# Attention stage: deeper probability ring, scoring and masking carried across pair boundaries, new evacuation points, and on-array masking in the fallback run

A Trainium2 kernel in raw Bass, reviewed for correctness before it was run.

## The reference

~~~python
import numpy as np
import jax
import jax.numpy as jnp
def _softmax(x, axis=-1):
    return jax.nn.softmax(x, axis=axis)
def _gelu(x):
    return jax.nn.gelu(x, approximate=True)
def _silu(x):
    return jax.nn.silu(x)
def _sigmoid(x):
    return jax.nn.sigmoid(x)
def _layernorm(x, axis=-1, eps=1e-05):
    m = jnp.mean(x, axis=axis, keepdims=True)
    v = jnp.var(x, axis=axis, keepdims=True)
    return (x - m) / jnp.sqrt(v + eps)
def _scatter_add(tgt, idx, src, axis=0):
    return tgt.at[idx].add(src)
def _segment_sum(src, seg, n):
    return jax.ops.segment_sum(src, seg, n)
kernel_name = 'mk_seq_preln_d1_jaxref_r4_aff5db'
def setup_inputs(seed: int=0):
    np.random.seed(seed)
    _w = jnp.asarray
    def _L0_attn_setup():
        import jax, jax.numpy as jnp
        import numpy as np
        WINDOW = 16
        B, S, E, H = (2, 512, 256, 16)
        HD = E // H
        def _blocked_mask(seq_len: int) -> jnp.ndarray:
            i = jnp.arange(seq_len)[:, None]
            j = jnp.arange(seq_len)[None, :]
            return (j <= i) & (j >= i - WINDOW)
        key = jax.random.key(seed)
        k1, k2, k3, k4, k5, k6 = jax.random.split(key, 6)
        input_embeddings = jax.random.normal(k1, (B, S, E), dtype=jnp.float32)
        token_ids = jax.random.randint(k2, (B, S), 0, 8000, dtype=jnp.int64)
        in_proj_weight = jax.random.normal(k3, (3 * E, E), dtype=jnp.float32) * 0.02
        in_proj_bias = jax.random.normal(k4, (3 * E,), dtype=jnp.float32) * 0.02
        out_proj_weight = jax.random.normal(k5, (E, E), dtype=jnp.float32) * 0.02
        out_proj_bias = jax.random.normal(k6, (E,), dtype=jnp.float32) * 0.02
        return {'input_embeddings': input_embeddings, 'token_ids': token_ids, 'in_proj_weight': in_proj_weight, 'in_proj_bias': in_proj_bias, 'out_proj_weight': out_proj_weight, 'out_proj_bias': out_proj_bias}
    _L0_attn_in = _L0_attn_setup()
    def _L0_ffn_setup():
        import jax, jax.numpy as jnp
        import numpy as np
        D_MODEL = 256
        key = jax.random.key(seed)
        k_x, k_w, k_a1, k_a2 = jax.random.split(key, 4)
        x = jax.random.normal(k_x, (4, 512, D_MODEL), dtype=jnp.float32)
        weight = jax.random.normal(k_w, (D_MODEL, D_MODEL), dtype=jnp.float32) * 0.02
        aux_weight1 = jax.random.normal(k_a1, (D_MODEL, D_MODEL), dtype=jnp.float32) * 0.02
        aux_weight2 = jax.random.normal(k_a2, (D_MODEL, D_MODEL), dtype=jnp.float32) * 0.02
        bias = jnp.zeros((D_MODEL,), dtype=jnp.float32)
        return {'x': x, 'weight': weight, 'aux_weight1': aux_weight1, 'aux_weight2': aux_weight2, 'bias': bias}
    _L0_ffn_in = _L0_ffn_setup()
    _d = {'L0_attn_input_embeddings': _L0_attn_in['input_embeddings'], 'L0_attn_token_ids': _L0_attn_in['token_ids'], 'L0_attn_in_proj_weight': _L0_attn_in['in_proj_weight'], 'L0_attn_in_proj_bias': _L0_attn_in['in_proj_bias'], 'L0_attn_out_proj_weight': _L0_attn_in['out_proj_weight'], 'L0_attn_out_proj_bias': _L0_attn_in['out_proj_bias'], 'L0_ffn_weight': _L0_ffn_in['weight'], 'L0_ffn_aux_weight1': _L0_ffn_in['aux_weight1'], 'L0_ffn_aux_weight2': _L0_ffn_in['aux_weight2'], 'L0_ffn_bias': _L0_ffn_in['bias']}
    _x0 = _d['L0_attn_input_embeddings']
    _d['L0_attn_input_embeddings'] = jax.random.normal(jax.random.fold_in(jax.random.key(seed), 1), (4, 2048, 256), dtype=_x0.dtype)
    del _x0
    return _d
def reference(L0_attn_input_embeddings, L0_attn_token_ids, L0_attn_in_proj_weight, L0_attn_in_proj_bias, L0_attn_out_proj_weight, L0_attn_out_proj_bias, L0_ffn_weight, L0_ffn_aux_weight1, L0_ffn_aux_weight2, L0_ffn_bias):
    def _L0_attn_ref(input_embeddings, token_ids, in_proj_weight, in_proj_bias, out_proj_weight, out_proj_bias):
        import jax, jax.numpy as jnp
        import numpy as np
        WINDOW = 16
        B, S, E, H = (2, 512, 256, 16)
        HD = E // H
        def _blocked_mask(seq_len: int) -> jnp.ndarray:
            i = jnp.arange(seq_len)[:, None]
            j = jnp.arange(seq_len)[None, :]
            return (j <= i) & (j >= i - WINDOW)
        x = input_embeddings
        b, s, e = x.shape
        qkv = jnp.einsum('bse,fe->bsf', x, in_proj_weight) + in_proj_bias
        q, k, v = jnp.split(qkv, 3, axis=-1)
        q = q.reshape(b, s, H, HD).transpose(0, 2, 1, 3)
        k = k.reshape(b, s, H, HD).transpose(0, 2, 1, 3)
        v = v.reshape(b, s, H, HD).transpose(0, 2, 1, 3)
        scale = 1.0 / jnp.sqrt(jnp.asarray(HD, dtype=x.dtype))
        scores = jnp.einsum('bhqd,bhkd->bhqk', q * scale, k)
        blocked = _blocked_mask(s)
        scores = jnp.where(blocked[None, None, :, :], -jnp.inf, scores)
        attn = jax.nn.softmax(scores, axis=-1)
        ctx = jnp.einsum('bhqk,bhkd->bhqd', attn, v)
        ctx = ctx.transpose(0, 2, 1, 3).reshape(b, s, e)
        out = jnp.einsum('bse,fe->bsf', ctx, out_proj_weight) + out_proj_bias
        return out
    def _L0_ffn_ref(x, weight, aux_weight1, aux_weight2, bias):
        import jax, jax.numpy as jnp
        import numpy as np
        D_MODEL = 256
        h = jnp.einsum('btc,cd->btd', x, weight)
        h = jnp.einsum('btc,cd->btd', h, aux_weight1)
        h = jnp.einsum('btc,cd->btd', h, aux_weight2)
        return jnp.tanh(h + bias)
    x = L0_attn_input_embeddings
    x = x + _L0_attn_ref(_layernorm(x, axis=-1), L0_attn_token_ids, L0_attn_in_proj_weight, L0_attn_in_proj_bias, L0_attn_out_proj_weight, L0_attn_out_proj_bias)
    x = x + _L0_ffn_ref(_layernorm(x, axis=-1), L0_ffn_weight, L0_ffn_aux_weight1, L0_ffn_aux_weight2, L0_ffn_bias)
    return x
_drawn_inputs = setup_inputs
def setup_inputs(seed=0):
    import zlib
    import numpy as np
    out = dict(_drawn_inputs(seed))
    spreads = {'L0_ffn_bias': (0.0, 2.0)}
    factors = {'L0_attn_in_proj_weight': 8.0,
     'L0_attn_in_proj_bias': 8.0,
     'L0_attn_out_proj_weight': 8.0,
     'L0_attn_out_proj_bias': 12.593,
     'L0_ffn_weight': 8.0,
     'L0_ffn_aux_weight1': 8.0,
     'L0_ffn_aux_weight2': 8.0}
    for name, (base, spread) in spreads.items():
        noise = np.random.default_rng([zlib.crc32(name.encode()), seed]).standard_normal(out[name].shape)
        drawn = base * np.exp(spread * noise) if base else spread * noise
        out[name] = jnp.asarray(drawn.astype(out[name].dtype))
    for name, factor in factors.items():
        out[name] = (out[name] * factor).astype(out[name].dtype)
    return out
~~~

## The kernel before

This version passed the check below.

Parts that the change does not touch are left out, as marked.

~~~python
from contextlib import ExitStack
import concourse.bass as bass
from concourse import mybir
F32 = mybir.dt.float32
BF16 = mybir.dt.bfloat16
I32 = mybir.dt.int32
ALU = mybir.AluOpType
ACT = mybir.ActivationFunctionType
AX = mybir.AxisListType
P = 128
BATCH, SEQ, EMB, HEADS = 4, 2048, 256, 16
HD = EMB // HEADS
WINDOW = 16
EPS = 1e-5
CHUNK = 512
CPB = SEQ // CHUNK
NCH = BATCH * CPB
TPC = CHUNK // P
HALVES = EMB // P
KBS = SEQ // P
HG = 4
PAIRS = BATCH * HALVES
PARTS = 3
Q_ROWS = (0, 0, 1, 0, 2, 1)
K_ROWS = (0, 1, 0, 2, 0, 1)
DOT = len(Q_ROWS) * HD
CONTRACT = DOT + PARTS
BAND = P + WINDOW
LEAST_SUM = 1e-26
SUM_FLOOR = 1e-30
MARGIN = 1.02
NEG = -3.0e38
def carry(eng, passed):
    eng.sem_inc(passed, 1)
def bass_preln_layer(nc, x, w_qkv_t, b_qk, b_v, w_o_t, b_o, w1_t, a1_t, a2, b_f, out):
    q_parts = nc.dram_tensor("q_parts", (PAIRS, PARTS, P, SEQ), BF16, kind="Internal").ap()
    k_parts = nc.dram_tensor("k_parts", (PAIRS, PARTS, P, SEQ), BF16, kind="Internal").ap()
    guards = nc.dram_tensor("guards", (PAIRS, PARTS, HEADS // HALVES, SEQ), BF16, kind="Internal").ap()
    v_ones = nc.dram_tensor("v_ones", (PAIRS, 2, P, KBS, HG * 2 * HD), F32, kind="Internal").ap()
    context = nc.dram_tensor("context", (PAIRS, P, SEQ), F32, kind="Internal").ap()
    with ExitStack() as ctx:
        def sb(name, shape, dt=F32):
            return ctx.enter_context(nc.sbuf_tensor(name, shape, dt))
# ... lines 44 to 56 left out
def project(nc, keep, x, w_qkv_t, b_qk, b_v, w_o_t, b_o, w1_t, a1_t, a2, b_f,
            q_parts, k_parts, guards, v_ones):
    with ExitStack() as ctx:
        def sb(name, shape, dt=F32):
            return ctx.enter_context(nc.sbuf_tensor(name, shape, dt))
        def bank(name, shape):
            return ctx.enter_context(nc.psum_tensor(name, shape, F32))
        def sem(name):
            return ctx.enter_context(nc.semaphore(name))
# ... lines 66 to 125 left out
        WEIGHTS = 9
        x_tiles = x.rearrange("(c t p) e -> c p t e", t=TPC, p=P)
        block = ctx.enter_context(nc.Block())
        def over_chunks(eng, step):
            with eng.Fori(0, BATCH - 1) as b:
                for cc in range(CPB):
# ... lines 132 to 137 left out
        def _(sp):
# ... lines 139 to 143 left out
            for dst, src in ((bias_v, b_v), (keep["bias_o"], b_o), (keep["bias_f"], b_f)):
                sp.dma_start(dst[:], src.partition_broadcast(P)).then_inc(weights_in, 16)
            def store(c, b, cc, more):
                par = cc % 2
                last_two = isinstance(b, int) and cc >= CPB - 2
# ... lines 149 to 179 left out
        def _(pool):
            pool.memset(ident[:], 0.0).then_inc(consts, 1)
            pool.memset(head_of[:], 1.0).then_inc(consts, 1)
            pool.memset(keep["minus_half"][:], -0.5).then_inc(consts, 1)
            pool.memset(keep["eps"][:], EPS).then_inc(consts, 1)
            pool.memset(guard[:], 0.0).then_inc(consts, 1)
            pool.memset(vaug[:], 1.0).then_inc(consts, 1)
            pool.wait_ge(consts, 6)
            pool.affine_select(out=ident[:], in_=ident[:], compare_op=ALU.not_equal, fill=1.0, base=0,
                               pattern=[[-1, P]], channel_multiplier=1).then_inc(consts, 1)
            pool.affine_select(out=head_of[:], in_=head_of[:], compare_op=ALU.is_ge, fill=0.0, base=0,
                               pattern=[[P, HALVES], [-HD, HEADS]], channel_multiplier=1).then_inc(consts, 1)
            pool.wait_ge(consts, 8)
            pool.affine_select(out=head_of[:], in_=head_of[:], compare_op=ALU.is_ge, fill=0.0, base=HD - 1,
                               pattern=[[-P, HALVES], [HD, HEADS]], channel_multiplier=-1).then_inc(consts, 1)
            def rsqrt(c):
                pool.wait_ge(stats_done, c + 1)
                pool.tensor_tensor(var_eps[:], mean_var[:, :, 1], keep["eps"][:], ALU.add).then_inc(eps_added, 1)
                pool.wait_ge(eps_added, c + 1)
                pool.tensor_tensor(rstd[:], var_eps[:], keep["minus_half"][:], ALU.pow).then_inc(rstd_done, 1)
            with pool.Fori(0, NCH) as c:
                rsqrt(c)
        @block.vector
        def _(dve):
            dve.sem_inc(low_done, 4)
            dve.sem_inc(v_copied, TPC)
            def normalise_a(c, b, cc):
# ... lines 207 to 212 left out
                for t in range(TPC):
                    last = dve.bn_aggr(mean_var[:, t], stats[:, t])
                last.then_inc(stats_done, 1)
            def normalise_b(c, b, cc):
                par = cc % 2
# ... lines 218 to 220 left out
                for t in range(TPC):
                    last = dve.tensor_scalar(xn[:, t], xin[:, par, t], mean_var[:, t, 0:1], rstd[:, t:t + 1],
                                             ALU.subtract, ALU.mult)
                last.then_inc(xn_done, 1)
            def split(c, b, cc, j):
                par = cc % 2
                dve.wait_ge(qk_copied, c * 4 + j + 1)
                dve.tensor_tensor(rest[:, j], qk_f[:, j], parts[:, par, j, 0], ALU.subtract).then_inc(rest_done, 1)
                dve.wait_ge(rest_done, c * 4 + j + 1)
                dve.tensor_copy(parts[:, par, j, 1], rest[:, j]).then_inc(mid_done, 1)
                dve.wait_ge(mid_done, c * 4 + j + 1)
                dve.tensor_tensor(parts[:, par, j, 2], rest[:, j], parts[:, par, j, 1],
                                  ALU.subtract).then_inc(low_done, 1)
            def step(c, b, cc, more):
                par = cc % 2
                dve.wait_ge(parts_out[par], uses(b, cc) * 64)
# ... lines 237 to 245 left out
                for t in range(TPC):
                    dve.wait_ge(v_ready, c * TPC + 2 * (t // 2) + 2)
                    dve.tensor_tensor(
                        vaug[:, par, :, t, :, 0:HD],
                        ps_v[:, t].rearrange("p (g h d) -> p g h d", g=HALVES * 2, h=HG),
                        bias_v[:].rearrange("p (g h d) -> p g h d", g=HALVES * 2, h=HG),
                        ALU.add).then_inc(v_copied, 1)
                dve.wait_ge(norms_ready, c + 1)
                if cc == 0:
                    dve.wait_ge(bound_done, b)
                dve.tensor_copy(q_sq[:, cc * CHUNK:(cc + 1) * CHUNK], ps_norm[0:HEADS]).then_inc(norms_copied, 1)
                dve.tensor_reduce(k_sq[:, cc:cc + 1], ps_norm[32:32 + HEADS], AX.X, ALU.max).then_inc(norms_copied, 1)
                if cc == CPB - 1:
                    dve.wait_ge(norms_copied, c * 2 + 2)
                    dve.tensor_reduce(k_max[:], k_sq[:], AX.X, ALU.max).then_inc(k_max_done, 1)
                    dve.wait_ge(bound_done, b + 1)
                    dve.wait_ge(guard_out, b * 32)
                    dve.tensor_scalar(guard[:, 0], bound[:], -MARGIN, None, ALU.mult).then_inc(guard_done, 1)
            normalise_a(0, 0, 0)
            dve.wait_ge(consts, 9)
            for half in range(HALVES):
                dve.wait_ge(a12_ready, HALVES)
                dve.tensor_copy(a12[:, half], ps_v[:, half]).then_inc(a12_copied, 1)
            for half in range(HALVES):
                dve.wait_ge(a12_ready, 2 * HALVES)
                dve.tensor_copy(keep["w_ffn"][:, half], ps_v[:, 2 + half]).then_inc(a12_copied, 1)
            normalise_b(0, 0, 0)
            over_chunks(dve, step)
        @block.scalar
        def _(act):
# ... lines 276 to 279 left out
            def copy_turned(c, cc):
                for half in range(HALVES):
                    act.wait_ge(turned, c * 2 + half + 1)
                    act.activation(xt[:, cc % 2, half], ps_turn[half][:], ACT.Identity).then_inc(turn_copied, 1)
            def step(c, b, cc, more):
                par = cc % 2
                act.wait_ge(parts_out[par], uses(b, cc) * 64)
# ... lines 287 to 305 left out
        def _(pe):
            def turn(c, half):
                carry(pe, passed)
                for t in range(TPC):
                    last = pe.transpose(ps_turn[half][:, t * P:(t + 1) * P], xn[:, t, half * P:(half + 1) * P],
                                        ident[:])
                last.then_inc(turned, 1)
            pe.wait_ge(weights_in, WEIGHTS * 16)
            for stage, (left, right) in enumerate(((a1t, a2s), (w1t, a12))):
                if stage:
                    pe.wait_ge(a12_copied, HALVES)
                for half in range(HALVES):
                    for k in range(HALVES):
                        last = pe.matmul(ps_v[:, 2 * stage + half], left[:, k, half * P:(half + 1) * P], right[:, k],
                                         start=(k == 0), stop=(k == HALVES - 1))
                    last.then_inc(a12_ready, 1)
            pe.wait_ge(consts, 9)
            pe.wait_ge(xn_done, 1)
            turn(0, 0)
            turn(0, 1)
            pe.wait_ge(a12_copied, 2 * HALVES)
            def step(c, b, cc, more):
                par = cc % 2
                pe.wait_ge(turn_copied, c * 2 + 2)
                for j in range(4):
                    pe.wait_ge(squared, c * 4 + j + 1)
                    for k in range(HALVES):
                        last = pe.matmul(ps_qk[:, j], w_qkv[:, k, j * P:(j + 1) * P], xt[:, par, k],
                                         start=(k == 0), stop=(k == HALVES - 1))
                    last.then_inc(qk_ready, 1)
                if more:
                    pe.wait_ge(xn_done, c + 2)
                    turn(c + 1, 0)
                pe.wait_ge(norms_copied, c * 2)
                if more:
                    turn(c + 1, 1)
                for t in range(TPC):
                    pe.wait_ge(v_copied, c * TPC + 2 * (t // 2) + 2)
                    for k in range(HALVES):
                        last = pe.matmul(ps_v[:, t], xt[:, par, k, t * P:(t + 1) * P], w_qkv[:, k, 2 * EMB:],
                                         start=(k == 0), stop=(k == HALVES - 1))
                    last.then_inc(v_ready, 1)
                pe.wait_ge(squared, c * 4 + 4 + 4)
                if more:
                    pe.wait_ge(turn_copied, c * 2 + 4)
                for j in range(4):
                    at = 32 * (j // 2)
                    last = pe.matmul(ps_norm[at:at + HEADS], head_of[:, j % 2], squares[:, j],
                                     start=(j % 2 == 0), stop=(j % 2 == 1))
                last.then_inc(norms_ready, 1)
            over_chunks(pe, step)
def attend(nc, keep, q_parts, k_parts, guards, v_ones, context):
    with ExitStack() as ctx:
        def sb(name, shape, dt=F32):
            return ctx.enter_context(nc.sbuf_tensor(name, shape, dt))
        def sem(name):
            return ctx.enter_context(nc.semaphore(name))
        RING = 24
        SBANKS = 6
        qs = sb("qs", [CONTRACT, 2, HG, SEQ], BF16)
        ks = sb("ks", [CONTRACT, 2, HG, SEQ], BF16)
        vs = sb("vs", [P, 2, KBS, HG, 2 * HD])
        probs = sb("probs", [P, RING, CHUNK])
        allowed = sb("allowed", [P, BAND])
        blocked = sb("blocked", [P, BAND])
        sums = sb("sums", [P, CHUNK])
        inverse = sb("inverse", [P, CHUNK])
        ctx_t = sb("ctx_t", [P, 2, CHUNK])
        sums_fine = sb("sums_fine", [P, CHUNK])
        fine = sb("fine", [P, 1])
        bad = sb("bad", [P, 1])
        any_bad = sb("any_bad", [P, 1])
        flag = sb("flag", [1, 1], I32)
        row_max = sb("row_max", [P, HG * KBS])
        guard_f = sb("guard_f", [HG * KBS, P])
        guard_rest = sb("guard_rest", [HG * KBS, P])
        guard_parts = sb("guard_parts", [HG * KBS, PARTS, P], BF16)
        scores = ctx.enter_context(nc.psum_tensor("scores", [P, SBANKS, CHUNK], F32))
        outs = ctx.enter_context(nc.psum_tensor("outs", [P, 2, CHUNK], F32))
        passed = sem("a_passed")
        consts = sem("a_consts")
        fine_ready = sem("fine_ready")
        all_bad = sem("all_bad")
        flag_ready = sem("flag_ready")
        tile_ring = scores[:].rearrange("p b q -> p (b q)")
        prob_ring = probs[:].rearrange("p b q -> p (b q)")
        TILES = 2 * CPB * KBS * HG
        EXPS = TILES // 2
        UNITS = TILES // HG
        STEPS = 2 * CPB
        def masked_units():
            found = {}
            for s in range(STEPS):
                qc = s % CPB
                for kb in range(KBS):
                    at = kb * P - qc * CHUNK
                    lo, hi = max(at, 0), min(at + BAND, CHUNK)
                    if lo < hi:
                        found[s * KBS + kb] = (lo, hi - lo, lo - at)
            return found
        MASKED = masked_units()
        MASKS = 2 * len(MASKED)
        class Run:
            def __init__(self, tag):
                self.loaded = [sem(f"{tag}_loaded0"), sem(f"{tag}_loaded1")]
                self.scored = sem(f"{tag}_scored")
                self.exped = sem(f"{tag}_exped")
                self.masked = sem(f"{tag}_masked")
                self.summed = sem(f"{tag}_summed")
                self.out_free = sem(f"{tag}_out_free")
                self.shuffled = sem(f"{tag}_shuffled")
                self.inverted = sem(f"{tag}_inverted")
                self.checked = sem(f"{tag}_checked")
                self.stored = [sem(f"{tag}_stored0"), sem(f"{tag}_stored1")]
        first, again = Run("first"), Run("again")
        LOADS = 2 * len(Q_ROWS) + 2
        def load(sp, n, par, loaded, values=True):
            def src(parts_dram, part):
                return parts_dram[bass.ds(n, 1), part, par * 64:par * 64 + 64].rearrange(
                    "o (h d) t -> d (o h) t", h=HG)
            for r in range(len(Q_ROWS)):
                rows = slice(r * HD, (r + 1) * HD)
                sp.dma_start(qs[rows, par], src(q_parts, Q_ROWS[r])).then_inc(loaded, 16)
                sp.dma_start(ks[rows, par], src(k_parts, K_ROWS[r])).then_inc(loaded, 16)
            if values:
                sp.dma_start(qs[DOT:CONTRACT, par],
                             guards[bass.ds(n, 1), :, par * HG:(par + 1) * HG].rearrange(
                                 "o a h t -> (o a) h t")).then_inc(loaded, 16)
                sp.dma_start(vs[:, par].rearrange("p k h n -> p (k h n)"),
                             v_ones[bass.ds(n, 1), par].rearrange("o p k n -> (o p) (k n)")).then_inc(loaded, 16)
        def run_sync(sp, r):
            for par in range(2):
                load(sp, 0, par, r.loaded[par])
            def stores(n, more):
                for par in range(2):
                    for qc in range(CPB):
                        s = par * CPB + qc
                        sp.wait_ge(r.checked, n * STEPS + s + 1)
                        carry(sp, passed)
                        for g in range(HG):
                            at = par * 64 + g * HD
                            sp.dma_start(
                                context[bass.ds(n, 1), at:at + HD, qc * CHUNK:(qc + 1) * CHUNK].rearrange(
                                    "o d t -> (o d) t"),
                                ctx_t[32 * g:32 * g + HD, s % 2]).then_inc(r.stored[s % 2], 16)
                    if more:
                        sp.wait_ge(r.summed, n * UNITS + (par + 1) * UNITS // 2)
                        carry(sp, passed)
                        load(sp, n + 1, par, r.loaded[par])
            with sp.Fori(0, PAIRS - 1) as n:
                stores(n, True)
            stores(PAIRS - 1, False)
            for par in range(2):
                sp.wait_ge(r.stored[par], PAIRS * CPB * 64)
        def run_tensor(pe, r):
            def score(n, u):
                s, kb = divmod(u, KBS)
                par, qc = divmod(s, CPB)
                if kb == 0 and qc == 0:
                    pe.wait_ge(r.loaded[par], n * (LOADS * 16) + LOADS * 16)
                for h in range(HG):
                    tile = u * HG + h
                    if tile % 2 == 0:
                        pe.wait_ge(r.exped, n * EXPS + max(tile // 2 - SBANKS // 2 + 1, 0))
                    last = pe.matmul(scores[:, tile % SBANKS], ks[:, par, h, kb * P:(kb + 1) * P],
                                     qs[:, par, h, qc * CHUNK:(qc + 1) * CHUNK], start=True, stop=True)
                    if tile % 2 == 1:
                        last.then_inc(r.scored, 1)
            def weigh(n, u):
                s, kb = divmod(u, KBS)
                par = s // CPB
                if kb == 0:
                    pe.wait_ge(r.out_free, n * STEPS + s + 1)
                pe.wait_ge(r.exped, n * EXPS + 2 * u + 2)
                if u in MASKED:
                    pe.wait_ge(r.masked, n * MASKS + 2 * (1 + sorted(MASKED).index(u)))
                for h in range(HG):
                    last = pe.matmul(outs[32 * h:32 * h + 32, s % 2], vs[:, par, kb, h],
                                     probs[:, (u * HG + h) % RING], start=(kb == 0), stop=(kb == KBS - 1))
                last.then_inc(r.summed, 1)
            with pe.Fori(0, PAIRS) as n:
                score(n, 0)
                score(n, 1)
                for u in range(UNITS):
                    if u + 2 < UNITS:
                        score(n, u + 2)
                    weigh(n, u)
        def run_scalar(act, r):
            with act.Fori(0, PAIRS) as n:
                for e in range(EXPS):
                    act.wait_ge(r.scored, n * EXPS + e + 1)
                    act.wait_ge(r.summed, n * UNITS + max((2 * e - RING) // HG + 1, 0))
                    a, b = 2 * e % SBANKS * CHUNK, 2 * e % RING * CHUNK
                    act.activation(prob_ring[:, b:b + 2 * CHUNK], tile_ring[:, a:a + 2 * CHUNK],
                                   ACT.Exp).then_inc(r.exped, 1)
        def run_vector(dve, r):
            dve.memset(sums_fine[:], 1.0).then_inc(r.out_free, 2)
            dve.wait_ge(r.out_free, 2)
            def evacuate(n, s):
                dve.wait_ge(r.summed, n * UNITS + (s + 1) * KBS)
                dve.wait_ge(r.checked, n * STEPS + s)
                carry(dve, passed)
                dve.stream_shuffle(sums[:], outs[:, s % 2], mask=[HD] * 32).then_inc(r.shuffled, 1)
                dve.wait_ge(r.shuffled, n * STEPS + s + 1)
                dve.tensor_scalar(inverse[:], sums[:], SUM_FLOOR, None, ALU.max).then_inc(r.inverted, 1)
                dve.wait_ge(r.inverted, n * (2 * STEPS) + 2 * s + 1)
                dve.reciprocal(inverse[:], inverse[:]).then_inc(r.inverted, 1)
                dve.wait_ge(r.inverted, n * (2 * STEPS) + 2 * s + 2)
                dve.wait_ge(r.stored[s % 2], (n * (STEPS // 2) + s // 2) * 64)
                dve.tensor_tensor(ctx_t[:, s % 2], outs[:, s % 2], inverse[:], ALU.mult).then_inc(r.out_free, 1)
                dve.scalar_tensor_tensor(out=sums_fine[:], in0=sums[:], scalar=LEAST_SUM, in1=sums_fine[:],
                                         op0=ALU.is_ge, op1=ALU.mult).then_inc(r.checked, 1)
            with dve.Fori(0, PAIRS) as n:
                for u in range(UNITS):
                    if u in MASKED:
                        lo, cols, at = MASKED[u]
                        for e in (2 * u, 2 * u + 1):
                            dve.wait_ge(r.exped, n * EXPS + e + 1)
                            tiles = probs[:, 2 * e % RING:2 * e % RING + 2, lo:lo + cols]
                            keep_row = allowed[:, at:at + cols].unsqueeze(1).to_broadcast([P, 2, cols])
                            dve.tensor_tensor(tiles, tiles, keep_row, ALU.mult).then_inc(r.masked, 1)
                    if u % KBS == 6 and u >= KBS:
                        evacuate(n, u // KBS - 1)
                evacuate(n, STEPS - 1)
        g_loaded = sem("g_loaded")
        g_scored = sem("g_scored")
        g_blocked = sem("g_blocked")
        g_maxed = sem("g_maxed")
        g_turned = sem("g_turned")
        g_high = sem("g_high")
        g_step = sem("g_step")
        g_ready = sem("g_ready")
        g_stored = sem("g_stored")
        g_through = sem("g_through")
        ROWS = HG * KBS
        G_LOADS = 2 * len(Q_ROWS) * 16
        def groups(eng, body):
            with eng.Fori(0, PAIRS) as n:
                for par in range(2):
                    body(n, par, n * 2 + par)
        def maxima_sync(sp):
            def body(n, par, g):
                sp.wait_ge(g_maxed, g * ROWS)
                carry(sp, passed)
                load(sp, n, par, g_loaded, values=False)
                sp.wait_ge(g_ready, g + 1)
                carry(sp, passed)
                dst = guards[bass.ds(n, 1), :, par * HG:(par + 1) * HG].rearrange(
                    "o a h (k q) -> (o h k) a q", q=P)
                sp.dma_start(dst, guard_parts[:]).then_inc(g_stored, 16)
                sp.wait_ge(g_stored, g * 16 + 16)
                carry(sp, passed)
            groups(sp, body)
        def maxima_tensor(pe):
            def body(n, par, g):
                pe.wait_ge(g_loaded, g * G_LOADS + G_LOADS)
                for row in range(ROWS):
                    h, qb = divmod(row, KBS)
                    pe.wait_ge(g_maxed, g * ROWS + row)
                    for c in range(CPB):
                        last = pe.matmul(scores[:, c], qs[0:DOT, par, h, qb * P:(qb + 1) * P],
                                         ks[0:DOT, par, h, c * CHUNK:(c + 1) * CHUNK], start=True, stop=True)
                    last.then_inc(g_scored, 1)
                pe.wait_ge(g_maxed, g * ROWS + ROWS)
                carry(pe, passed)
                pe.transpose(outs[0:ROWS, 0, 0:P], row_max[:], keep["ident"][:]).then_inc(g_turned, 1)
            groups(pe, body)
        def maxima_vector(dve):
            def body(n, par, g):
                for row in range(ROWS):
                    qb = row % KBS
                    lo = max(qb * P - WINDOW, 0)
                    at = lo - (qb * P - WINDOW)
                    dve.wait_ge(g_scored, g * ROWS + row + 1)
                    band = tile_ring[:, lo:qb * P + P]
                    dve.tensor_tensor(band, band, blocked[:, at:BAND], ALU.add).then_inc(g_blocked, 1)
                    dve.wait_ge(g_blocked, g * ROWS + row + 1)
                    if row == 0:
                        dve.wait_ge(g_turned, g)
                    dve.tensor_reduce(row_max[:, row:row + 1], tile_ring[:, 0:SEQ], AX.X,
                                      ALU.max).then_inc(g_maxed, 1)
                dve.wait_ge(g_turned, g + 1)
                dve.wait_ge(g_stored, g * 16)
                dve.tensor_scalar(guard_f[:], outs[0:ROWS, 0, 0:P], -1.0, None, ALU.mult).then_inc(g_step, 1)
                dve.wait_ge(g_step, g * 4 + 1)
                dve.tensor_copy(guard_parts[:, 0], guard_f[:]).then_inc(g_step, 1)
                dve.wait_ge(g_step, g * 4 + 2)
                dve.tensor_tensor(guard_rest[:], guard_f[:], guard_parts[:, 0], ALU.subtract).then_inc(g_step, 1)
                dve.wait_ge(g_step, g * 4 + 3)
                dve.tensor_copy(guard_parts[:, 1], guard_rest[:]).then_inc(g_step, 1)
                dve.wait_ge(g_step, g * 4 + 4)
                dve.tensor_tensor(guard_parts[:, 2], guard_rest[:], guard_parts[:, 1],
                                  ALU.subtract).then_inc(g_ready, 1)
            groups(dve, body)
        block = ctx.enter_context(nc.Block())
        def if_bad(eng, body):
            eng.wait_ge(flag_ready, 1)
            found = eng.value_load(flag[0:1, 0:1], min_val=0, max_val=1)
            with eng.If(found > 0):
                body()
        @block.sync
        def _(sp):
            sp.wait_ge(consts, 6)
            run_sync(sp, first)
            def general():
                maxima_sync(sp)
                run_sync(sp, again)
            if_bad(sp, general)
        @block.gpsimd
        def _(pool):
            pool.memset(allowed[:], 0.0).then_inc(consts, 1)
            pool.wait_ge(consts, 2)
            pool.affine_select(out=allowed[:], in_=allowed[:], compare_op=ALU.is_ge, fill=1.0, base=0,
                               pattern=[[1, BAND]], channel_multiplier=-1).then_inc(consts, 1)
            pool.wait_ge(consts, 3)
            pool.affine_select(out=allowed[:], in_=allowed[:], compare_op=ALU.is_ge, fill=1.0, base=WINDOW,
                               pattern=[[-1, BAND]], channel_multiplier=1).then_inc(consts, 1)
            pool.wait_ge(consts, 4)
            pool.tensor_scalar(blocked[:], allowed[:], 1.0, -NEG, ALU.subtract, ALU.mult).then_inc(consts, 2)
            pool.wait_ge(fine_ready, 2)
            pool.partition_all_reduce(any_bad[:], bad[:], P, bass.bass_isa.ReduceOp.max).then_inc(all_bad, 1)
        @block.tensor
        def _(pe):
            pe.wait_ge(consts, 6)
            run_tensor(pe, first)
            def general():
                maxima_tensor(pe)
                pe.wait_ge(g_ready, 2 * PAIRS)
                run_tensor(pe, again)
            if_bad(pe, general)
        @block.scalar
        def _(act):
            run_scalar(act, first)
            if_bad(act, lambda: run_scalar(act, again))
        @block.vector
        def _(dve):
            dve.memset(ks[DOT:CONTRACT], 1.0).then_inc(consts, 1)
            dve.wait_ge(consts, 6)
            run_vector(dve, first)
            dve.wait_ge(first.checked, PAIRS * STEPS)
            dve.tensor_reduce(fine[:], sums_fine[:], AX.X, ALU.min).then_inc(fine_ready, 1)
            dve.wait_ge(fine_ready, 1)
            dve.tensor_scalar(bad[:], fine[:], -1.0, 1.0, ALU.mult, ALU.add).then_inc(fine_ready, 1)
            dve.wait_ge(all_bad, 1)
            dve.tensor_copy(flag[:], any_bad[0:1]).then_inc(flag_ready, 1)
            def general():
                maxima_vector(dve)
                run_vector(dve, again)
            if_bad(dve, general)
def finish(nc, keep, x, context, out):
    with ExitStack() as ctx:
        def sb(name, shape, dt=F32):
            return ctx.enter_context(nc.sbuf_tensor(name, shape, dt))
        def bank(name, shape):
            return ctx.enter_context(nc.psum_tensor(name, shape, F32))
        def sem(name):
            return ctx.enter_context(nc.semaphore(name))
        ident = keep["ident"]
        ctx_in = sb("ctx_in", [P, 2, HALVES, CHUNK])
        xin = sb("f_xin", [P, 2, TPC, EMB])
        xb = sb("xb", [P, 2, TPC, EMB])
# ... lines 667 to 671 left out
        xn = sb("f_xn", [P, TPC, EMB])
        xt = sb("f_xt", [P, HALVES, CHUNK])
        pre = sb("pre", [P, TPC, EMB])
        squashed = sb("squashed", [P, TPC, EMB])
# ... lines 676 to 699 left out
        block = ctx.enter_context(nc.Block())
        def over_chunks(eng, step):
            with eng.Fori(0, BATCH - 1) as b:
                for cc in range(CPB):
# ... lines 704 to 711 left out
        def _(sp):
            def load(c, b, cc):
# ... lines 714 to 716 left out
                sp.dma_start(xin[:, par], x_tiles[bass.ds(c, 1)].rearrange("o p t e -> (o p) t e")
                             ).then_inc(data_in[par], 16)
            def step(c, b, cc, more):
                last_two = isinstance(b, int) and cc >= CPB - 2
                if not last_two:
# ... lines 722 to 736 left out
        def _(pool):
            bias = keep["bias_o"][:].unsqueeze(1).to_broadcast([P, TPC, EMB])
            def add_bias(c, b, cc):
                par = cc % 2
                pool.wait_ge(data_in[par], uses(b, cc) * 32 + 32)
                if not (isinstance(b, int) and b == 0 and cc < 2):
                    pool.wait_ge(x2_done, (c - 1) * TPC)
                pool.tensor_tensor(xb[:, par], xin[:, par], bias, ALU.add).then_inc(biased, 1)
            def step(c, b, cc, more):
                pool.wait_ge(stats_done, c + 1)
                pool.tensor_tensor(var_eps[:], mean_var[:, :, 1], keep["eps"][:], ALU.add).then_inc(eps_added, 1)
                pool.wait_ge(eps_added, c + 1)
                pool.tensor_tensor(rstd[:], var_eps[:], keep["minus_half"][:], ALU.pow).then_inc(rstd_done, 1)
                last_two = isinstance(b, int) and cc >= CPB - 2
                if not last_two:
# ... lines 752 to 756 left out
        def _(dve):
            def normalise(c, b, cc):
# ... lines 759 to 762 left out
                for t in range(TPC):
                    dve.wait_ge(y_ready, c * TPC + 2 * (t // 2) + 2)
                    dve.tensor_tensor(x2[:, par, t], ps_y[:, t], xb[:, par, t], ALU.add).then_inc(x2_done, 1)
                    dve.wait_ge(x2_done, c * TPC + t + 1)
                    dve.bn_stats(stats[:, t], x2[:, par, t]).then_inc(stats_step, 1)
                dve.wait_ge(stats_step, c * TPC + TPC)
                carry(dve, passed)
                for t in range(TPC):
                    last = dve.bn_aggr(mean_var[:, t], stats[:, t])
                last.then_inc(stats_done, 1)
                dve.wait_ge(stats_done, c + 1)
                dve.wait_ge(rstd_done, c + 1)
                dve.wait_ge(turned, c * 2)
                for t in range(TPC):
                    last = dve.tensor_scalar(xn[:, t], x2[:, par, t], mean_var[:, t, 0:1], rstd[:, t:t + 1],
                                             ALU.subtract, ALU.mult)
                last.then_inc(xn_done, 1)
            def step(c, b, cc, more):
                if more:
                    normalise(c + 1, *after(b, cc, 1))
                dve.wait_ge(squash_done, c)
                for t in range(TPC):
                    dve.wait_ge(f_ready, c * TPC + 2 * (t // 2) + 2)
                    dve.tensor_tensor(pre[:, t], ps_f[:, t], keep["bias_f"][:], ALU.add).then_inc(pre_done, 1)
                dve.wait_ge(squash_done, c + 1)
                dve.wait_ge(stored[cc % 2], uses(b, cc) * 16)
                dve.tensor_tensor(result[:, cc % 2], x2[:, cc % 2], squashed[:], ALU.add).then_inc(result_done, 1)
            normalise(0, 0, 0)
            over_chunks(dve, step)
        @block.scalar
        def _(act):
            def step(c, b, cc, more):
                for half in range(HALVES):
                    act.wait_ge(turned, c * 2 + half + 1)
# ... lines 797 to 803 left out
        def _(pe):
            def project_out(c, b, cc):
                par = cc % 2
                pe.wait_ge(data_in[par], uses(b, cc) * 32 + 32)
                for t in range(TPC):
                    if not (isinstance(c, int) and c == 0):
                        pe.wait_ge(x2_done, (c - 1) * TPC + 2 * (t // 2) + 2)
                    for k in range(HALVES):
                        last = pe.matmul(ps_y[:, t], ctx_in[:, par, k, t * P:(t + 1) * P], keep["w_o"][:, k],
                                         start=(k == 0), stop=(k == HALVES - 1))
                    last.then_inc(y_ready, 1)
            def step(c, b, cc, more):
                pe.wait_ge(xn_done, c + 1)
                for half in range(HALVES):
                    pe.wait_ge(turn_copied, c * 2)
                    carry(pe, passed)
                    for t in range(TPC):
                        last = pe.transpose(ps_turn[:, half, t * P:(t + 1) * P], xn[:, t, half * P:(half + 1) * P],
                                            ident[:])
                    last.then_inc(turned, 1)
                if more:
                    project_out(c + 1, *after(b, cc, 1))
                pe.wait_ge(turn_copied, c * 2 + 2)
                pe.wait_ge(pre_done, c * TPC)
                for t in range(TPC):
                    for k in range(HALVES):
                        last = pe.matmul(ps_f[:, t], xt[:, k, t * P:(t + 1) * P], keep["w_ffn"][:, k],
                                         start=(k == 0), stop=(k == HALVES - 1))
                    last.then_inc(f_ready, 1)
            project_out(0, 0, 0)
            over_chunks(pe, step)
def kernel(**inputs):
# ... lines 836 to 855 left out
    for name, a in arrays.items():
        a = _np.ascontiguousarray(a)
        feed["in_" + name] = a
        args.append(nc.dram_tensor("in_" + name, a.shape, _mybir.dt.from_np(a.dtype), kind="ExternalInput").ap())
    args.append(nc.dram_tensor("out_0", (BATCH * SEQ, EMB), F32, kind="ExternalOutput").ap())
# ... lines 861 to 864 left out
~~~

## The change

The change keeps TensorE and ScalarE busy across the boundary between (batch, half) pairs: the scores of the next pair's first two units are issued inside the current pair, and VectorE masks that pair's first units before the last evacuation. The probability ring grows from 24 to 32 slots so that it divides a pair's 512 tiles. `r.summed` starts with a credit of `SPARE` units, and the last exponential of a pair moves to another PSUM bank pair. Evacuations move to points away from the masked units. In the fallback run, blocked scores are pushed to -3e38 by an extra identity matmul before the exponential.

~~~diff
--- before.py
+++ after.py
@@ -359,16 +359,18 @@
         def sb(name, shape, dt=F32):
             return ctx.enter_context(nc.sbuf_tensor(name, shape, dt))
         def sem(name):
             return ctx.enter_context(nc.semaphore(name))
-        RING = 24
+        RING = 32
         SBANKS = 6
         qs = sb("qs", [CONTRACT, 2, HG, SEQ], BF16)
         ks = sb("ks", [CONTRACT, 2, HG, SEQ], BF16)
         vs = sb("vs", [P, 2, KBS, HG, 2 * HD])
         probs = sb("probs", [P, RING, CHUNK])
         allowed = sb("allowed", [P, BAND])
         blocked = sb("blocked", [P, BAND])
+        blocked_bf = sb("blocked_bf", [P, BAND], BF16)
+        ident_bf = sb("ident_bf", [P, P], BF16)
         sums = sb("sums", [P, CHUNK])
         inverse = sb("inverse", [P, CHUNK])
         ctx_t = sb("ctx_t", [P, 2, CHUNK])
         sums_fine = sb("sums_fine", [P, CHUNK])
@@ -392,8 +394,9 @@
         TILES = 2 * CPB * KBS * HG
         EXPS = TILES // 2
         UNITS = TILES // HG
         STEPS = 2 * CPB
+        SPARE = RING // HG
         def masked_units():
             found = {}
             for s in range(STEPS):
                 qc = s % CPB
@@ -416,8 +419,18 @@
                 self.shuffled = sem(f"{tag}_shuffled")
                 self.inverted = sem(f"{tag}_inverted")
                 self.checked = sem(f"{tag}_checked")
                 self.stored = [sem(f"{tag}_stored0"), sem(f"{tag}_stored1")]
+        EVACUATE_AT = {0: 5, 1: 9, 2: 3, 3: 4}
+        def over_pairs(eng, body):
+            with eng.Fori(0, PAIRS - 1) as n:
+                body(n, True)
+            body(PAIRS - 1, False)
+        def bank_pair(e):
+            return 1 if e == EXPS - 1 else e % (SBANKS // 2)
+        def bank_user(e):
+            before = max(x for x in range(-EXPS, e) if bank_pair(x % EXPS) == bank_pair(e))
+            return before + 1
         first, again = Run("first"), Run("again")
         LOADS = 2 * len(Q_ROWS) + 2
         def load(sp, n, par, loaded, values=True):
             def src(parts_dram, part):
@@ -435,9 +448,9 @@
                              v_ones[bass.ds(n, 1), par].rearrange("o p k n -> (o p) (k n)")).then_inc(loaded, 16)
         def run_sync(sp, r):
             for par in range(2):
                 load(sp, 0, par, r.loaded[par])
-            def stores(n, more):
+            def body(n, more):
                 for par in range(2):
                     for qc in range(CPB):
                         s = par * CPB + qc
                         sp.wait_ge(r.checked, n * STEPS + s + 1)
@@ -448,29 +461,34 @@
                                 context[bass.ds(n, 1), at:at + HD, qc * CHUNK:(qc + 1) * CHUNK].rearrange(
                                     "o d t -> (o d) t"),
                                 ctx_t[32 * g:32 * g + HD, s % 2]).then_inc(r.stored[s % 2], 16)
                     if more:
-                        sp.wait_ge(r.summed, n * UNITS + (par + 1) * UNITS // 2)
+                        sp.wait_ge(r.summed, n * UNITS + (par + 1) * UNITS // 2 + SPARE)
                         carry(sp, passed)
                         load(sp, n + 1, par, r.loaded[par])
-            with sp.Fori(0, PAIRS - 1) as n:
-                stores(n, True)
-            stores(PAIRS - 1, False)
+            over_pairs(sp, body)
             for par in range(2):
                 sp.wait_ge(r.stored[par], PAIRS * CPB * 64)
-        def run_tensor(pe, r):
+        def run_tensor(pe, r, block_first):
             def score(n, u):
                 s, kb = divmod(u, KBS)
                 par, qc = divmod(s, CPB)
                 if kb == 0 and qc == 0:
                     pe.wait_ge(r.loaded[par], n * (LOADS * 16) + LOADS * 16)
                 for h in range(HG):
-                    tile = u * HG + h
-                    if tile % 2 == 0:
-                        pe.wait_ge(r.exped, n * EXPS + max(tile // 2 - SBANKS // 2 + 1, 0))
-                    last = pe.matmul(scores[:, tile % SBANKS], ks[:, par, h, kb * P:(kb + 1) * P],
-                                     qs[:, par, h, qc * CHUNK:(qc + 1) * CHUNK], start=True, stop=True)
-                    if tile % 2 == 1:
+                    e, side = divmod(u * HG + h, 2)
+                    bank = 2 * bank_pair(e) + side
+                    done = bank_user(e)
+                    if side == 0 and not (done <= 0 and isinstance(n, int) and n == 0):
+                        pe.wait_ge(r.exped, n * EXPS + done)
+                    add = block_first and u in MASKED
+                    last = pe.matmul(scores[:, bank], ks[:, par, h, kb * P:(kb + 1) * P],
+                                     qs[:, par, h, qc * CHUNK:(qc + 1) * CHUNK], start=True, stop=not add)
+                    if add:
+                        lo, cols, at = MASKED[u]
+                        last = pe.matmul(scores[:, bank, lo:lo + cols], ident_bf[:],
+                                         blocked_bf[:, at:at + cols], start=False, stop=True)
+                    if side == 1:
                         last.then_inc(r.scored, 1)
             def weigh(n, u):
                 s, kb = divmod(u, KBS)
                 par = s // CPB
@@ -482,28 +500,32 @@
                 for h in range(HG):
                     last = pe.matmul(outs[32 * h:32 * h + 32, s % 2], vs[:, par, kb, h],
                                      probs[:, (u * HG + h) % RING], start=(kb == 0), stop=(kb == KBS - 1))
                 last.then_inc(r.summed, 1)
-            with pe.Fori(0, PAIRS) as n:
-                score(n, 0)
-                score(n, 1)
+            def body(n, more):
                 for u in range(UNITS):
                     if u + 2 < UNITS:
                         score(n, u + 2)
+                    elif more:
+                        score(n + 1, u + 2 - UNITS)
                     weigh(n, u)
+            score(0, 0)
+            score(0, 1)
+            over_pairs(pe, body)
         def run_scalar(act, r):
             with act.Fori(0, PAIRS) as n:
                 for e in range(EXPS):
                     act.wait_ge(r.scored, n * EXPS + e + 1)
-                    act.wait_ge(r.summed, n * UNITS + max((2 * e - RING) // HG + 1, 0))
-                    a, b = 2 * e % SBANKS * CHUNK, 2 * e % RING * CHUNK
+                    act.wait_ge(r.summed, n * UNITS + (2 * e) // HG + 1)
+                    a, b = 2 * bank_pair(e) * CHUNK, 2 * e % RING * CHUNK
                     act.activation(prob_ring[:, b:b + 2 * CHUNK], tile_ring[:, a:a + 2 * CHUNK],
                                    ACT.Exp).then_inc(r.exped, 1)
         def run_vector(dve, r):
+            dve.sem_inc(r.summed, SPARE)
             dve.memset(sums_fine[:], 1.0).then_inc(r.out_free, 2)
             dve.wait_ge(r.out_free, 2)
             def evacuate(n, s):
-                dve.wait_ge(r.summed, n * UNITS + (s + 1) * KBS)
+                dve.wait_ge(r.summed, n * UNITS + (s + 1) * KBS + SPARE)
                 dve.wait_ge(r.checked, n * STEPS + s)
                 carry(dve, passed)
                 dve.stream_shuffle(sums[:], outs[:, s % 2], mask=[HD] * 32).then_inc(r.shuffled, 1)
                 dve.wait_ge(r.shuffled, n * STEPS + s + 1)
@@ -514,20 +536,31 @@
                 dve.wait_ge(r.stored[s % 2], (n * (STEPS // 2) + s // 2) * 64)
                 dve.tensor_tensor(ctx_t[:, s % 2], outs[:, s % 2], inverse[:], ALU.mult).then_inc(r.out_free, 1)
                 dve.scalar_tensor_tensor(out=sums_fine[:], in0=sums[:], scalar=LEAST_SUM, in1=sums_fine[:],
                                          op0=ALU.is_ge, op1=ALU.mult).then_inc(r.checked, 1)
-            with dve.Fori(0, PAIRS) as n:
-                for u in range(UNITS):
+            def mask(n, u):
+                lo, cols, at = MASKED[u]
+                for e in (2 * u, 2 * u + 1):
+                    dve.wait_ge(r.exped, n * EXPS + e + 1)
+                    tiles = probs[:, 2 * e % RING:2 * e % RING + 2, lo:lo + cols]
+                    keep_row = allowed[:, at:at + cols].unsqueeze(1).to_broadcast([P, 2, cols])
+                    dve.tensor_tensor(tiles, tiles, keep_row, ALU.mult).then_inc(r.masked, 1)
+            EARLY = EVACUATE_AT[0]
+            def body(n, more):
+                for u in range(EARLY, UNITS):
                     if u in MASKED:
-                        lo, cols, at = MASKED[u]
-                        for e in (2 * u, 2 * u + 1):
-                            dve.wait_ge(r.exped, n * EXPS + e + 1)
-                            tiles = probs[:, 2 * e % RING:2 * e % RING + 2, lo:lo + cols]
-                            keep_row = allowed[:, at:at + cols].unsqueeze(1).to_broadcast([P, 2, cols])
-                            dve.tensor_tensor(tiles, tiles, keep_row, ALU.mult).then_inc(r.masked, 1)
-                    if u % KBS == 6 and u >= KBS:
-                        evacuate(n, u // KBS - 1)
+                        mask(n, u)
+                    s, kb = divmod(u, KBS)
+                    if s and kb == EVACUATE_AT[s % CPB]:
+                        evacuate(n, s - 1)
+                for u in range(EARLY):
+                    if more and u in MASKED:
+                        mask(n + 1, u)
                 evacuate(n, STEPS - 1)
+            for u in range(EARLY):
+                if u in MASKED:
+                    mask(0, u)
+            over_pairs(dve, body)
         g_loaded = sem("g_loaded")
         g_scored = sem("g_scored")
         g_blocked = sem("g_blocked")
         g_maxed = sem("g_maxed")
@@ -604,9 +637,9 @@
             with eng.If(found > 0):
                 body()
         @block.sync
         def _(sp):
-            sp.wait_ge(consts, 6)
+            sp.wait_ge(consts, 7)
             run_sync(sp, first)
             def general():
                 maxima_sync(sp)
                 run_sync(sp, again)
@@ -620,28 +653,31 @@
             pool.wait_ge(consts, 3)
             pool.affine_select(out=allowed[:], in_=allowed[:], compare_op=ALU.is_ge, fill=1.0, base=WINDOW,
                                pattern=[[-1, BAND]], channel_multiplier=1).then_inc(consts, 1)
             pool.wait_ge(consts, 4)
-            pool.tensor_scalar(blocked[:], allowed[:], 1.0, -NEG, ALU.subtract, ALU.mult).then_inc(consts, 2)
+            pool.tensor_scalar(blocked[:], allowed[:], 1.0, -NEG, ALU.subtract, ALU.mult).then_inc(consts, 1)
+            pool.tensor_copy(ident_bf[:], keep["ident"][:]).then_inc(consts, 1)
+            pool.wait_ge(consts, 6)
+            pool.tensor_copy(blocked_bf[:], blocked[:]).then_inc(consts, 1)
             pool.wait_ge(fine_ready, 2)
             pool.partition_all_reduce(any_bad[:], bad[:], P, bass.bass_isa.ReduceOp.max).then_inc(all_bad, 1)
         @block.tensor
         def _(pe):
-            pe.wait_ge(consts, 6)
-            run_tensor(pe, first)
+            pe.wait_ge(consts, 7)
+            run_tensor(pe, first, False)
             def general():
                 maxima_tensor(pe)
                 pe.wait_ge(g_ready, 2 * PAIRS)
-                run_tensor(pe, again)
+                run_tensor(pe, again, True)
             if_bad(pe, general)
         @block.scalar
         def _(act):
             run_scalar(act, first)
             if_bad(act, lambda: run_scalar(act, again))
         @block.vector
         def _(dve):
             dve.memset(ks[DOT:CONTRACT], 1.0).then_inc(consts, 1)
-            dve.wait_ge(consts, 6)
+            dve.wait_ge(consts, 7)
             run_vector(dve, first)
             dve.wait_ge(first.checked, PAIRS * STEPS)
             dve.tensor_reduce(fine[:], sums_fine[:], AX.X, ALU.min).then_inc(fine_ready, 1)
             dve.wait_ge(fine_ready, 1)
~~~

## The check

The check is the build for the chip, then a run in the instruction-level simulator with its race detector on. The run must end, and the outputs must be finite and agree with the reference within bounds. The ways it can end:

A. it passes
B. a data race: two accesses to the same memory (SBUF, PSUM or DRAM) that nothing orders, a PSUM bank conflict among them
C. a semaphore race: a wait that different increments can meet, or an increment or clear that is not ordered with a wait and can change what the wait sees
D. deadlock or hang: instructions wait on each other for ever, whether the build finds the cycle, the simulator stops, or the run times out
E. NaN or inf turns up in an output or on the way
F. wrong values: finite, but they differ from the reference by more than the check allows
G. a read of memory that was never written or still holds another tile's data, or an access out of bounds
H. the build refuses the kernel: no space, an operand or instruction that the hardware rules do not allow, or a check of the builder such as low-precision accumulation
I. the chip stops the program with an error

## The review, before the run

Constants: TILES 512, EXPS 256, UNITS 128, STEPS 8, SPARE 8, 38 masked units, MASKS 76.

**Score banks (PE writes, ACT reads).** `bank_pair` gives 252→0, 253→1, 254→2, 255→1, then 0→0, 1→1, 2→2 for the next pair. `bank_user` gives -3, 0, -1 for e = 0, 1, 2. These mean exps 252, 255 and 254 of the previous pair are done, which are the true last users. e=3 gives 1 and e=255 gives 254, also right. ACT uses the same `2 * bank_pair(e) * CHUNK`. Waits are skipped only for integer n == 0 with done ≤ 0, when no exponential of that run has used the bank. In the fallback, `g_maxed` and `g_ready` order the earlier readers.

**Probability ring.** 512 % 32 = 0, so the slots line up across pairs. Unit U reuses the slots of U-8. ACT waits for `n * UNITS + (2 * e) // HG + 1`, that is U+1. With the credit of 8 this means U-7 weighs, so weigh U-8 is complete. That weigh waited on `masked`, so VectorE's in-place write is ordered too.

**Mixed producers on `summed`.** VectorE adds 8 and PE adds the rest. PE's first weigh waits on `out_free`, raised by the memset after `dve.sem_inc(r.summed, SPARE)`. It also waits on `exped`, whose first increment needs that credit. The VectorE increment therefore precedes every PE increment, and no wait can be met two ways. The SP and evacuation waits both gained `+ SPARE`, and both runs prime their own semaphore. This place deserves the least trust, since it depends on cross-engine order.

**Deadlock at the pair boundary.** At u=126, PE issues `score(n + 1, 0)`, whose e=1 needs exp 255. That exp needs score 127, issued at u=125, and weigh 119, so it can run. The loads of half 0 for n+1 come after evacuation 3 (unit 69) and weigh 63, well before u=126.

VectorE masks units 0–3 of n+1 before `evacuate(n, STEPS - 1)`. Those need scores up to unit 3 and weigh (n+1, 0). That weigh needs `out_free` ≥ 8(n+1)+1, which is evacuation (n, 6), already done at step 7, kb 4. Only weigh (n+1, 16) needs evacuation (n, 7). SP loads half 0 of n+1 before it waits on stores 4–7, so no cycle forms there.

**Evacuation and masks.** Points 5, 9, 3, 4 give evacuations 0–6 inside the loop and 7 at its end, eight per pair. Each precedes the next step's weigh into the same `outs` bank. Masked units are visited in increasing order across pairs, matching `n * MASKS + 2 * (1 + index)`. The last trip skips early masks through `more`.

**Loads.** Half 0 is overwritten after weigh 63 and half 1 after weigh 127. Early scores of n+1 read only half 0, behind `loaded[0]` at 224 per pair.

**`consts`.** DVE 1, memset 1, two selects, `blocked` 1, `ident_bf` 1, `blocked_bf` 1: seven. The three waits that read 6 now read 7. Pool waits for 6 before it reads `blocked`.

**Fallback matmul.** Both operands are bf16. bf16(-3e38) is finite. The second matmul uses `start=False` on columns the first has just written, so by the PSUM page of the Trainium skill it accumulates. The mask indices match VectorE's. The norm bound leaves sums roughly above e^-51 by estimate, against 1e-26, so this path probably stays unexecuted, but it must build.

**Space.** qs 32 KiB, ks 32, vs 16, probs 64, the rest of the stage about 14, kept tensors about 7: near 165 KiB per partition. PSUM stays at 6 + 2 banks.

**Expressions.** `(n + 1) * EXPS - 3` on a loop variable resembles the `(c - 1) * TPC` already called with c + 1. The PE and VectorE loop bodies are now emitted twice, also inside the `If`, as SP's was.

**Numerics of the first run.** The arithmetic is unchanged.

Chances: A 0.88, B 0.03, C 0.03, D 0.02, E 0.01, F 0.01, G 0.005, H 0.01, I 0.005.
Forecast: A

## The result

The version passed the check.

## Which parts matter

Each of these was run through the same check:

- the change without its part at lines 467 to 493 (from `tile = u * HG + h`) of the kernel before: gave wrong values ("output 0 (4, 2048, 256): relative error 8.209e-02 (under 2e-2 is asked for); farthest at (1, 1939, 127): 11.73550796508789 for 1.2507396936416626")
- the change without its part at lines 497 to 505 (from `act.wait_ge(r.summed, n * UNITS + max((2 * e - RING) // HG + 1, 0))`) of the kernel before: failed with a data race ("PsumBankConflict: PSUM bank conflict (core 0): Activation READ(scores) and the earlier PE WRITE(scores) both use PSUM bank 0, partitions 0-31, and nothing orders them: the earlier instruction is PE instruction #1473 and engine Activation is only synchronized with PE instructions through #1468. Two engines may not access one 2048-byte PSUM bank within the same 32-partition quadrant at the same time, reads included and whether or not their bytes overlap (here partitions 0-127 on PE and 0-127 on Activation): the bank is one single-ported RAM per partition a")
- the change without its part at lines 518 to 624 (from `with dve.Fori(0, PAIRS) as n:`) of the kernel before: deadlocked ("DeadlockException: Deadlock detected! / simulate(): machine quiescent with 6 timeline(s) still parked — deadlock: /   core 0 I-14024: parked on SemWait { wait: SyncWait { sync_type: semaphore, id: 134, ant_name: Some("a_consts"), wait_mode: sem_ge_imm, wait_value: Some(7), wait_reg: None }, receive_overhead_ns: 11 }")

## Why

**Score banks at the pair boundary.** PE writes `scores[:, bank]` with `bank = 2 * bank_pair(e) + side`, and ACT reads at `2 * bank_pair(e) * CHUNK`. The plain rule `e % 3` and `bank_pair` differ only at e = 255: the plain rule gives pair 0 and `bank_pair` gives pair 1. Two of the part runs decide that both engines must follow the same map.

- Without the PE part, PE goes back to `tile % SBANKS`. It puts tiles 510 and 511 in banks 0 and 1, while ACT reads banks 2 and 3, which hold older scores. The old PE loop also waits for all of the previous pair's exponentials before it starts the next pair, so nothing overlaps. The run gave wrong values, with relative error 8.209e-02. The farthest point, position 1939, lies in the last query chunk, where unit 127 works.
- Without the part that begins at ACT's wait, ACT reads bank pair 0 for e = 255. PE meanwhile writes e = 0 of the next pair there. For that write `bank_user(0)` is -3, so PE waits only until exponential 252 is done. Nothing orders the write with the read of 255, and the run reported a conflict on PSUM bank 0 between `Activation READ(scores)` and `PE WRITE(scores)`.

With the whole change, `bank_user` gives -3, 0 and -1 for e = 0, 1 and 2. These wait for exponentials 252, 255 and 254, the last users of pairs 0, 1 and 2.

**`consts`.** The tally is VectorE's memset 1, Pool's memset 1, two selects, `blocked` 1, `ident_bf` 1 and `blocked_bf` 1, which makes seven. The third part run restored `.then_inc(consts, 2)` and dropped the two copies, so the sum stopped at six. In code order, VectorE increments once and then waits for 7, while Pool makes its increments and then waits for `fine_ready`. VectorE raises `fine_ready` only after its own wait for 7, so neither can go on. The tool shows a timeline parked on `a_consts` at 7. This run says nothing about the reordered masks.

**Probability ring.** 512 tiles divide by 32, so unit U always reuses the slots of unit U-8. ACT's wait `n * UNITS + (2 * e) // HG + 1` on a semaphore that starts at 8 means weigh U-8 is done. With a ring of 24 the remainder would be 8, and the same formula would release slots too early at a boundary. Not run.

**Credit on `summed`.** `dve.sem_inc(r.summed, SPARE)` precedes the memset that raises `out_free`, and PE's first weigh waits on `out_free`. The SP and evacuation waits both gained `+ SPARE`. An evacuation without it could read `outs` eight weighs early. The second part run removed the credit along with ACT's bank map, so its race does not isolate the credit.

**Order at the boundary.** Masks of the next pair's units 0 to 3 stand before `evacuate(n, STEPS - 1)` in VectorE's code. Weigh (n+1, 0) needs `out_free` at 8(n+1)+1. The memset's 2 and the seven evacuations (n, 0) to (n, 6) give exactly that. The first weigh that needs the last evacuation is (n+1, 16), so VectorE can finish the masks first. If the early masks reached units that are scored only after weigh 16, the two engines would block each other. Not run.

**Not settled.** No printed output shows whether the fallback behind `if_bad` executed. If it did not, the identity matmul that adds `blocked_bf` is shown to build and no more. The new evacuation points were not tried alone.

## On a chip

The PSUM page of the Trainium skill says the chip neither stalls nor arbitrates a bank collision but raises an error and mostly damages the data, so the `scores` ordering must also hold at real timings; it rests on semaphore waits in the code, which do not depend on speed. Nothing shown tells whether the fallback's masked scores ran even in the simulator, so that path stays open on a chip.

## The review in hindsight

The forecast was right. The deciding step was the bank paragraph: it worked out 252→0, 253→1, 254→2, 255→1, checked `bank_user` for e = 0, 1, 2 against the true last users, and then checked that "ACT uses the same `2 * bank_pair(e) * CHUNK`". The first two part runs each break that agreement, along with other lines, once with wrong values and once with a bank conflict. The `consts` tally of seven was the other step that a part run confirmed, by a deadlock at 7.

The review gave its least trust to the mixed producers of `summed`. Its argument there is sound by reading, but no run isolates the credit, and one place the runs showed to be sensitive was the bank map. It marked the fallback as probably unexecuted and gave its sum bound as an estimate; the result does not settle either.

## What to carry to other kernels

When a software pipeline is carried across a loop boundary, check that every ring's period divides the trip, or that one shared function maps index to slot for both the writer and the reader. In either case, work out by number the last user of each slot for the first few items of the next trip, and check that the new writer's wait covers it: a one-sided map can give stale values if the engines stay ordered and a bank conflict if they do not. When setup steps are added behind a counting semaphore, add up all increments again and compare the sum with every wait.
